# A change to a kernel

A Trainium2 kernel in Tile for eight cores. Each change is traced through the code before it is run; then its result is given, and at the end why.

## The inputs

From the reference program:

~~~python
kernel_name = 'mk_seq_postln_d1_jaxref_r8_02c4b4'
_drawn_inputs = setup_float32
def setup_float32(seed: int=0):
    np.random.seed(seed)
    _w = jnp.asarray
    def _L0_attn_setup():
        import jax, jax.numpy as jnp
        import numpy as np
        DIM = 128
        HEADS = 16
        DIM_HEAD = DIM // HEADS
        LATENT = DIM // 4
        SCALE = DIM_HEAD ** (-0.5)
        key = jax.random.key(0)
        ks = jax.random.split(key, 8)
        B, S = (2, 256)
        init = lambda k, shape, fan_in: jax.random.normal(k, shape, jnp.float32) * fan_in ** (-0.5)
        return {'x': jax.random.normal(ks[0], (B, S, DIM), jnp.float32), 'Wq': init(ks[1], (DIM, DIM), DIM), 'bq': jnp.zeros((DIM,), jnp.float32), 'Wl': init(ks[2], (DIM, LATENT), DIM), 'bl': jnp.zeros((LATENT,), jnp.float32), 'Wk': init(ks[3], (LATENT, DIM), LATENT), 'bk': jnp.zeros((DIM,), jnp.float32), 'Wv': init(ks[4], (LATENT, DIM), LATENT), 'bv': jnp.zeros((DIM,), jnp.float32), 'Wo': init(ks[5], (DIM, DIM), DIM), 'bo': jnp.zeros((DIM,), jnp.float32)}
    _L0_attn_in = _L0_attn_setup()
    def _L0_ffn_setup():
        import jax, jax.numpy as jnp
        import numpy as np
        B, L, H, E, FF, C = (4, 256, 128, 8, 512, 2)
        key = jax.random.key(0)
        ks = jax.random.split(key, 6)
        s = 0.02
        return {'x': jax.random.normal(ks[0], (B, L, H), dtype=jnp.float32), 'Wg': jax.random.normal(ks[1], (H, E), dtype=jnp.float32) * s, 'W1': jax.random.normal(ks[2], (E, H, FF), dtype=jnp.float32) * s, 'b1': jnp.zeros((E, FF), dtype=jnp.float32), 'W2': jax.random.normal(ks[3], (E, FF, H), dtype=jnp.float32) * s, 'b2': jnp.zeros((E, H), dtype=jnp.float32)}
    _L0_ffn_in = _L0_ffn_setup()
    _d = {'L0_attn_x': _L0_attn_in['x'], 'L0_attn_Wq': _L0_attn_in['Wq'], 'L0_attn_bq': _L0_attn_in['bq'], 'L0_attn_Wl': _L0_attn_in['Wl'], 'L0_attn_bl': _L0_attn_in['bl'], 'L0_attn_Wk': _L0_attn_in['Wk'], 'L0_attn_bk': _L0_attn_in['bk'], 'L0_attn_Wv': _L0_attn_in['Wv'], 'L0_attn_bv': _L0_attn_in['bv'], 'L0_attn_Wo': _L0_attn_in['Wo'], 'L0_attn_bo': _L0_attn_in['bo'], 'L0_ffn_Wg': _L0_ffn_in['Wg'], 'L0_ffn_W1': _L0_ffn_in['W1'], 'L0_ffn_b1': _L0_ffn_in['b1'], 'L0_ffn_W2': _L0_ffn_in['W2'], 'L0_ffn_b2': _L0_ffn_in['b2']}
    _x0 = _d['L0_attn_x']
    _d['L0_attn_x'] = jax.random.normal(jax.random.fold_in(jax.random.key(0), 1), (16, 256, 128), dtype=_x0.dtype)
    del _x0
    return _d
def setup_float32(seed=0):
    import zlib
    import numpy as np
    out = dict(_drawn_inputs(seed))
    spreads = {'L0_attn_bq': (0.0, 0.436),
     'L0_attn_bl': (0.0, 0.1),
     'L0_attn_bk': (0.0, 0.8),
     'L0_attn_bv': (0.0, 0.1),
     'L0_attn_bo': (0.0, 0.1),
     'L0_ffn_b1': (0.0, 0.427),
     'L0_ffn_b2': (0.0, 0.1)}
    factors = {}
    for name, (base, spread) in spreads.items():
        noise = np.random.default_rng([zlib.crc32(name.encode()), seed]).standard_normal(out[name].shape)
        drawn = base * np.exp(spread * noise) if base else spread * noise
        out[name] = jnp.asarray(drawn.astype(out[name].dtype))
    for name, factor in factors.items():
        out[name] = (out[name] * factor).astype(out[name].dtype)
    return out
def setup_inputs():
    return {k: jnp.asarray(v).astype(jnp.bfloat16) for k, v in setup_float32(0).items()}
~~~

## The kernel

This version passes the check below.

~~~python
import numpy as np
import ml_dtypes
import concourse.bass as bass
from concourse import mybir
from concourse.libnrt import CoreAddress, get_dma_mask_from_physical, logical_to_physical_core_id
BF16 = mybir.dt.bfloat16
FP16 = mybir.dt.float16
F32 = mybir.dt.float32
ALU = mybir.AluOpType
ACTF = mybir.ActivationFunctionType
AX = mybir.AxisListType
ET = mybir.EngineType
DIM = 128
NH = 16
DH = 8
LAT = 32
E = 8
FF = 512
K_SEL = 1024
EPS = 1e-5
SCALE = DH ** -0.5
NCAND = 16
NITER = 6
GROUPS = [list(range(8))]
def input_shard_spec():
    return {"L0_attn_x": (("core_a", "core_b", "hbm"), None, None)}
def _consts():
    p = np.arange(128)
    ident = np.eye(128, dtype=np.float32)
    cbf = ident.astype(ml_dtypes.bfloat16)
    cols = []
    for v in range(4):
        cols.append(((p % 32) // 8 == v).astype(np.float32))
    c = p % NCAND
    offs = [2.0 * (c + 1) / 17.0 ** (i + 1) for i in range(NITER)] + [np.zeros(128)]
    cols.append(offs[0] - 1.0)
    for i in range(NITER):
        cols.append(offs[i + 1] - offs[i])
    for i in range(NITER):
        cols += [np.full(128, 2.0 / 17.0 ** (i + 1))] * NCAND
    cf = np.stack(cols, axis=1).astype(np.float32)
    cf = np.concatenate([cf, ident], axis=1).astype(np.float32)
    c16 = (p[:, None] % NCAND == np.arange(NCAND)[None, :]).astype(np.float16)
    return cbf, np.ascontiguousarray(cf), c16
def kernel(tc, ins, outs):
    nc = tc.nc
    out = outs[0]
    x_d = ins["L0_attn_x"]
    cbf_np, cf_np, c16_np = _consts()
    cbf_d = nc.inline_tensor(cbf_np, name="k_cbf")
    cf_d = nc.inline_tensor(cf_np, name="k_cf")
    c16_d = nc.inline_tensor(c16_np, name="k_c16")
    NCF = cf_np.shape[1]
    with tc.sbuf_pool(name="w", bufs=1) as wp, tc.sbuf_pool(name="work", bufs=4) as kp, \
            tc.psum_pool(name="small", bufs=1) as smp, tc.manual_schedule(engines={ET.PE, ET.Activation, ET.DVE, ET.Pool, ET.SP}):
        a2a_in = wp.tile([128, 512], F32, name="a2a_in")
        a2a_out = wp.tile([128, 512], F32, name="a2a_out")
        tau_all = wp.tile([1, 8, 1], F32, name="tau_all")
        o_mine = [wp.tile([128, 2, 128], BF16, name=f"o_mine{b}") for b in range(2)]
        o_all = [wp.tile([128, 8, 256], BF16, name=f"o_all{b}") for b in range(2)]
        with tc.collective(replica_groups=GROUPS, shared_outs=[a2a_out[:], tau_all[:], o_all[0][:], o_all[1][:]],
                           sems=4) as cc:
            s_a2a, s_tau, *s_out = cc.sems
            x_sb = wp.tile([128, 4, 128], BF16, name="x_sb")
            cbf = wp.tile([128, 128], BF16, name="cbf")
            ident = cbf[:, 0:128]
            wl = wp.tile([128, 128], BF16, name="wl")
            wq = wp.tile([128, 128], BF16, name="wq")
            wk = wp.tile([128, 128], BF16, name="wk")
            wv = wp.tile([128, 128], BF16, name="wv")
            bl = wp.tile([128, 1], BF16, name="bl")
            bq = wp.tile([128, 1], BF16, name="bq")
            bo = wp.tile([128, 128], BF16, name="bo")
            wo = wp.tile([128, 128], BF16, name="wo")
            cf = wp.tile([128, NCF], F32, name="cf")
            m16 = wp.tile([128, NCAND], FP16, name="m16")
            wg = wp.tile([128, E], BF16, name="wg")
            wg0 = wp.tile([128, E], BF16, name="wg0")
            w1 = wp.tile([128, E, FF], BF16, name="w1")
            w10 = wp.tile([128, E, FF], BF16, name="w10")
            w2 = wp.tile([128, E, 4, 128], BF16, name="w2")
            b2z = wp.tile([128, 4, 128], BF16, name="b2z")
            dum = wp.tile([1, 8], F32, name="dum")
            onesb = wp.tile([128, 128], BF16, name="onesb")
            km = wp.tile([128, 2, 4, 256], BF16, name="km")
            nc.vector.memset(onesb[:], 1.0)
            nc.vector.memset(dum[:], 0.0)
            nc.vector.memset(wk[:], 0.0)
            nc.vector.memset(wv[:], 0.0)
            nc.vector.memset(wl[:, LAT:128], 0.0)
            nc.vector.memset(bl[:], 0.0)
            nc.vector.memset(bl[LAT:LAT + 1, :], 1.0)
            nc.vector.memset(km[:, 0], 0.0)
            def xload(eng, b):
                eng.dma_start(out=x_sb[:, 2 * b:2 * b + 2, :], in_=x_d[b].rearrange("(p i) d -> p i d", i=2))
            xload(nc.sync, 0)
            nc.scalar.dma_start(out=cbf[:], in_=cbf_d[:, :])
            nc.sync.dma_start(out=wl[:, 0:LAT], in_=ins["L0_attn_Wl"][:, :])
            nc.scalar.dma_start(out=wq[:], in_=ins["L0_attn_Wq"][:, :])
            nc.sync.dma_start(out=wk[0:LAT, :], in_=ins["L0_attn_Wk"][:, :])
            nc.scalar.dma_start(out=wk[LAT:LAT + 1, :], in_=ins["L0_attn_bk"][:].unsqueeze(0))
            nc.sync.dma_start(out=cf[:], in_=cf_d[:, :])
            xload(nc.sync, 1)
            nc.gpsimd.dma_start(out=bl[0:LAT, :], in_=ins["L0_attn_bl"][:].unsqueeze(1))
            nc.gpsimd.dma_start(out=bq[:], in_=ins["L0_attn_bq"][:].unsqueeze(1))
            nc.gpsimd.dma_start(out=wv[0:LAT, :], in_=ins["L0_attn_Wv"][:, :])
            nc.gpsimd.dma_start(out=wv[LAT:LAT + 1, :], in_=ins["L0_attn_bv"][:].unsqueeze(0))
            vmask = cf[:, 0:4]
            C0 = 4
            C1 = C0 + 1 + NITER
            C2 = C1 + NITER * NCAND
            identf = cf[:, C2:C2 + 128]
            nc.scalar.activation(dum[:], dum[:], ACTF.Exp)
            gbh = wp.tile([128, 128], BF16, name="gbh")
            gb = wp.tile([128, 4, E], F32, name="gb")
            ones_f = wp.tile([1, 128], F32, name="ones_f")
            mhalf = wp.tile([128, 4], F32, name="mhalf")
            half = wp.tile([128, 1], F32, name="half")
            latT = wp.tile([128, 512], BF16, name="latT")
            vaug = wp.tile([128, 4, NH, DH + 1], BF16, name="vaug")
            ht = wp.tile([128, 4, 128], BF16, name="ht")
            nc.vector.memset(vaug[:, :, :, DH:DH + 1], 1.0)
            nc.vector.memset(ht[:, :, 0:1], 1.0)
            nc.vector.memset(bo[:], 0.0)
            nc.vector.memset(gbh[:], 0.0)
            nc.gpsimd.memset(mhalf[:], -0.5)
            nc.gpsimd.memset(half[:], 0.5)
            nc.gpsimd.memset(km[:, 1], 0.0)
            nc.gpsimd.memset(ones_f[:], 1.0)
            nc.gpsimd.memset(b2z[:], 0.0)
            nc.gpsimd.memset(w10[0:1, :, :], 0.0)
            nc.sync.dma_start(out=wo[:], in_=ins["L0_attn_Wo"][:, :])
            nc.sync.dma_start(out=bo[0:1, :], in_=ins["L0_attn_bo"][:].unsqueeze(0))
            nc.sync.dma_start(out=m16[:], in_=c16_d[:, :])
            nc.sync.dma_start(out=wg[:], in_=ins["L0_ffn_Wg"][:, :])
            nc.sync.dma_start(out=wg0[:], in_=ins["L0_ffn_Wg"][0:1, :].broadcast_to([128, E]))
            W1 = ins["L0_ffn_W1"]
            nc.sync.dma_start(out=w1[0:1, :, :], in_=ins["L0_ffn_b1"][:, :].unsqueeze(0))
            for g in range(2):
                es = slice(4 * g, 4 * g + 4)
                nc.sync.dma_start(out=w1[1:128, es, :], in_=W1[es, 1:128, :].rearrange("e h f -> h e f"))
                nc.sync.dma_start(out=w10[1:128, es, :],
                                  in_=W1[es, 0:1, :].rearrange("e h f -> h e f").broadcast_to([127, 4, FF]))
            for g in range(2):
                es = slice(4 * g, 4 * g + 4)
                nc.sync.dma_start(out=w2[:, es], in_=ins["L0_ffn_W2"][es].rearrange("e (c p) h -> p e c h", p=128))
            for t in range(4):
                nc.sync.dma_start(out=b2z[8 * t:8 * t + 8, t, :], in_=ins["L0_ffn_b2"][:, :])
            xT = wp.tile([128, 512], BF16, name="xT")
            qT = wp.tile([128, 512], BF16, name="qT")
            qm = wp.tile([128, 2, 4, 256], BF16, name="qm")
            h_sb = wp.tile([128, 4, 128], BF16, name="h_sb")
            hT = wp.tile([128, 4, 128], BF16, name="hT")
            def tok(b):
                return slice(b * 256, (b + 1) * 256)
            def warm(n, tag):
                w_ps = smp.tile([128, 128], F32, name="w_ps", tag=tag)
                for _ in range(n):
                    nc.tensor.matmul(w_ps[:], lhsT=onesb[:], rhs=onesb[:], start=True, stop=True)
            def proj_x(b, tag):
                t_ps = smp.tile([128, 256], BF16, name="t_ps", tag=tag)
                for i in range(2):
                    nc.tensor.transpose(t_ps[:, i * 128:(i + 1) * 128], x_sb[:, 2 * b + i, :], ident)
                nc.vector.tensor_copy(xT[:, tok(b)], t_ps[:])
            def proj_lat(b, tag):
                lat_ps = smp.tile([128, 256], F32, name="lat_ps", tag=tag)
                nc.tensor.matmul(lat_ps[:], lhsT=wl[:], rhs=xT[:, tok(b)], start=True, stop=True)
                nc.vector.tensor_scalar(latT[:, tok(b)], lat_ps[:], bl[:], None, op0=ALU.add)
            def proj_q(b, dst, eng):
                nc.tensor.matmul(dst, lhsT=wq[:], rhs=xT[:, tok(b)], start=True, stop=True)
                if eng is nc.scalar:
                    nc.scalar.activation(qT[:, tok(b)], dst, ACTF.Identity, bias=bq[:])
                else:
                    nc.vector.tensor_scalar(qT[:, tok(b)], dst, bq[:], None, op0=ALU.add)
            def proj_k(b, dst):
                nc.tensor.matmul(dst, lhsT=wk[:], rhs=latT[:, tok(b)], start=True, stop=True)
            def rows_k(b, src, r, eng):
                rows = slice(32 * r, 32 * r + 32)
                if eng is nc.scalar:
                    nc.scalar.copy(km[rows, b, r, :], src[rows, :])
                else:
                    nc.vector.tensor_copy(km[rows, b, r, :], src[rows, :])
            def mask_q(b, v):
                nc.vector.tensor_scalar(qm[:, b, v, :], qT[:, tok(b)], vmask[:, v:v + 1], None, op0=ALU.mult)
            def proj_v(b, tag):
                v_ps = smp.tile([128, 2, 128], F32, name="v_ps", tag=tag)
                for i in range(2):
                    t = 2 * b + i
                    nc.tensor.matmul(v_ps[:, i, :], lhsT=latT[:, t * 128:(t + 1) * 128], rhs=wv[:],
                                     start=True, stop=True)
                nc.vector.tensor_copy(vaug[:, 2 * b:2 * b + 2, :, 0:DH],
                                      v_ps[:].rearrange("p t (h d) -> p t h d", h=NH))
            UNITS = [(b, jb, rp, vp) for b in range(2) for jb in range(2) for vp in range(2) for rp in range(2)]
            s_tiles, p_tiles, pvs = {}, {}, {}
            def scores(g):
                b, jb, rp, vp = UNITS[g]
                s_ps = bigp.tile([128, 2, 2, 256], F32, name="s_ps", tag="bg")
                s_tiles[g] = s_ps
                for ri in range(2):
                    nc.tensor.matmul(s_ps[:, ri], lhsT=km[:, b, 2 * rp + ri, jb * 128:(jb + 1) * 128],
                                     rhs=qm[:, b, 2 * vp:2 * vp + 2, :], start=True, stop=True)
            def expo(g):
                pt = kp.tile([128, 2, 2, 256], BF16, name="pt")
                p_tiles[g] = pt
                nc.scalar.activation(pt[:], s_tiles.pop(g)[:], ACTF.Exp, scale=SCALE)
            def pvmul(g):
                b, jb, rp, vp = UNITS[g]
                blk = 2 * b + jb
                first = g % 8 == 0
                if first:
                    pvs[b] = smp.tile([128, 2, NH, DH + 1], F32, name="pv", tag="B" if b == 0 else "A")
                pv, pt = pvs[b], p_tiles.pop(g)
                for ri in range(2):
                    for vi in range(2):
                        h = 4 * (2 * rp + ri) + 2 * vp + vi
                        for ib in range(2):
                            nc.tensor.matmul(pv[:, ib, h, :], lhsT=pt[:, ri, vi, ib * 128:(ib + 1) * 128],
                                             rhs=vaug[:, blk, h, :], start=first, stop=(jb == 1),
                                             skip_group_check=True)
                            first = False
            ats, ys, mvs, rss = {}, {}, {}, {}
            def att_norm(b):
                pv = pvs.pop(b)
                rec = kp.tile([128, 2, NH], F32, name="rec")
                nc.vector.reciprocal(rec[:], pv[:, :, :, DH])
                at = kp.tile([128, 2, 128], BF16, name="at")
                nc.vector.tensor_tensor(at[:].rearrange("p i (h d) -> p i h d", h=NH), pv[:, :, :, 0:DH],
                                        rec[:].unsqueeze(3).broadcast_to([128, 2, NH, DH]), op=ALU.mult)
                ats[b] = at
            def att_res(b, tag):
                y_ps = smp.tile([128, 2, 128], F32, name="y_ps", tag=tag)
                ys[b] = y_ps
                for i in range(2):
                    nc.tensor.matmul(y_ps[:, i, :], lhsT=ident, rhs=x_sb[:, 2 * b + i, :], start=(i == 0), stop=False,
                                     skip_group_check=True)
                    nc.tensor.matmul(y_ps[:, i, :], lhsT=onesb[:], rhs=bo[:], start=False, stop=False,
                                     skip_group_check=True)
            def att_T(b, tag):
                aT_ps = smp.tile([128, 2, 128], BF16, name="aT_ps", tag=tag)
                for i in range(2):
                    nc.tensor.transpose(aT_ps[:, i, :], ats[b][:, i, :], ident)
                aT = kp.tile([128, 2, 128], BF16, name="aT")
                nc.vector.tensor_copy(aT[:], aT_ps[:])
                ats[b] = aT
            def att_out(b):
                aT = ats.pop(b)
                for i in range(2):
                    nc.tensor.matmul(ys[b][:, i, :], lhsT=aT[:, i, :], rhs=wo[:], start=False, stop=True,
                                     skip_group_check=True)
            def ln_stats(src, key):
                st = kp.tile([128, 2, 6], F32, name="st")
                mv = kp.tile([128, 2, 2], F32, name="mv")
                for i in range(2):
                    nc.vector.bn_stats(st[:, i, :], src[:, i, :])
                for i in range(2):
                    nc.vector.bn_aggr(mv[:, i, :], st[:, i, :])
                ve = kp.tile([128, 2], F32, name="ve")
                nc.vector.tensor_scalar(ve[:], mv[:, :, 1], EPS, None, op0=ALU.add)
                rs = kp.tile([128, 2], F32, name="rs")
                nc.gpsimd.tensor_tensor(rs[:], ve[:], mhalf[:, 0:2], op=ALU.pow)
                mvs[key], rss[key] = mv, rs
            def att_ht(b):
                for i in range(2):
                    nc.vector.tensor_scalar(ht[:, 2 * b + i, 1:128], ys[b][:, i, 1:128], mvs[b][:, i, 0:1],
                                            rss[b][:, i:i + 1], op0=ALU.subtract, op1=ALU.mult)
            def att_h(b):
                for i in range(2):
                    nc.vector.tensor_scalar(h_sb[:, 2 * b + i, :], ys[b][:, i, :], mvs[b][:, i, 0:1],
                                            rss[b][:, i:i + 1], op0=ALU.subtract, op1=ALU.mult)
            def ht_T(b, tag):
                hT_ps = smp.tile([128, 2, 128], BF16, name="hT_ps", tag=tag)
                for i in range(2):
                    nc.tensor.transpose(hT_ps[:, i, :], ht[:, 2 * b + i, :], ident)
                nc.vector.tensor_copy(hT[:, 2 * b:2 * b + 2, :], hT_ps[:])
            hTf = hT[:].rearrange("p t k -> p (t k)")
            def logits(b, tag):
                l_ps = smp.tile([128, 256], F32, name="l_ps", tag=tag)
                nc.tensor.matmul(l_ps[:], lhsT=wgr[:].rearrange("p e c -> p (e c)"), rhs=hTf[:, tok(b)],
                                 start=True, stop=True)
                nc.vector.tensor_copy(a2a_in[:, tok(b)], l_ps[:])
            lt = wp.tile([128, 4, E], F32, name="lt")
            def logits_T(b, tag):
                lt_ps = smp.tile([128, 2, E], F32, name="lt_ps", tag=tag)
                for i in range(2):
                    t = 2 * b + i
                    nc.tensor.matmul(lt_ps[:, i, :], lhsT=a2a_in[:, t * 128:(t + 1) * 128],
                                     rhs=identf.rearrange("p (e c) -> p e c", c=NCAND)[:, :, 0],
                                     start=True, stop=True)
                nc.vector.tensor_copy(lt[:, 2 * b:2 * b + 2, :], lt_ps[:])
            wgp = wp.tile([128, E], BF16, name="wgp")
            wgr = wp.tile([128, E, NCAND], BF16, name="wgr")
            w1p = wp.tile([128, E, FF], BF16, name="w1p")
            sq = wp.tile([128, E], BF16, name="sq")
            bnd2 = wp.tile([128, 1], F32, name="bnd2")
            bnd = wp.tile([128, 1], F32, name="bnd")
            off = wp.tile([128, 1 + NITER], F32, name="off")
            stp = wp.tile([128, NITER, NCAND + 1], F32, name="stp")
            def prep_gate(tag):
                nc.vector.tensor_sub(wgp[:], wg[:], wg0[:])
                nc.vector.tensor_copy(wgr[:], wgp[:].unsqueeze(2).broadcast_to([128, E, NCAND]))
                nc.vector.tensor_mul(sq[:], wg[:], wg[:])
                nrm_ps = smp.tile([128, E], F32, name="nrm_ps", tag=tag)
                nc.tensor.matmul(nrm_ps[:], lhsT=onesb[:], rhs=sq[:], start=True, stop=True)
                nc.vector.tensor_reduce(bnd2[:], nrm_ps[:], axis=AX.X, op=ALU.max)
                nc.vector.tensor_scalar(bnd2[:], bnd2[:], 128.0 * 1.05, 1e-12, op0=ALU.mult, op1=ALU.add)
                nc.gpsimd.tensor_tensor(bnd[:], bnd2[:], half[:], op=ALU.pow)
            def prep_steps():
                nc.vector.tensor_scalar(off[:], cf[:, C0:C1], bnd[:], None, op0=ALU.mult)
                nc.vector.tensor_scalar(stp[:, :, 0:NCAND], cf[:, C1:C2].rearrange("p (i c) -> p i c", c=NCAND),
                                        bnd[:], None, op0=ALU.mult)
            def prep_w1(e):
                nc.vector.tensor_sub(w1p[:, e, :], w1[:, e, :], w10[:, e, :])
            FU = [(b, e) for b in range(2) for e in range(E)]
            u_tiles, h_tiles, y2s = {}, {}, {}
            ysb = wp.tile([128, E, 4, 128], BF16, name="ysb")
            def ffn1(f, half_):
                b, e = FU[f]
                if half_ == 0:
                    u_tiles[f] = fp.tile([128, 4, 256], F32, name="u_ps", tag="u")
                for c in (2 * half_, 2 * half_ + 1):
                    nc.tensor.matmul(u_tiles[f][:, c, :], lhsT=w1p[:, e, c * 128:(c + 1) * 128], rhs=hTf[:, tok(b)],
                                     start=True, stop=True)
            def gelu(f):
                hid = kp.tile([128, 4, 256], BF16, name="hid")
                h_tiles[f] = hid
                nc.scalar.activation(hid[:], u_tiles.pop(f)[:], ACTF.Gelu)
            def ffn2(f, i):
                b, e = FU[f]
                if i == 0:
                    y2s[f] = fp.tile([128, 2, 128], F32, name="y2", tag="y2")
                hid = h_tiles[f]
                for c in range(4):
                    nc.tensor.matmul(y2s[f][:, i, :], lhsT=hid[:, c, i * 128:(i + 1) * 128], rhs=w2[:, e, c, :],
                                     start=(c == 0), stop=(c == 3))
            def ffn_ev(f):
                b, e = FU[f]
                y2 = y2s.pop(f)
                if f in GATED:
                    for i in range(2):
                        nc.vector.tensor_scalar(ysb[:, e, 2 * b + i, :], y2[:, i, :], gb[:, 2 * b + i, e:e + 1], None,
                                                op0=ALU.mult)
                elif f % 4 == 3:
                    nc.scalar.copy(ysb[:, e, 2 * b:2 * b + 2, :], y2[:])
                else:
                    nc.vector.tensor_copy(ysb[:, e, 2 * b:2 * b + 2, :], y2[:])
            cmp = wp.tile([128, 512], FP16, name="cmp")
            srch = {}
            def search_init():
                n_ps = smp.tile([128, NCAND + 1], F32, name="n_ps", tag="B")
                nc.vector.memset(n_ps[:, NCAND:NCAND + 1], 1e9)
                srch["n"] = n_ps
                srch["cand"] = off[:, 0:1]
            def search_count(it):
                cnt = kp.tile([128, 1], FP16, name="cnt")
                with nc.allow_low_precision(reason="counts up to 512 are exact in fp16"):
                    nc.vector.tensor_scalar(cmp[:], a2a_out[:], srch["cand"], 0.0, op0=ALU.is_ge, op1=ALU.add,
                                            accum_out=cnt[:])
                srch["cnt"] = cnt
                nc.vector.tensor_add(stp[:, it, NCAND:NCAND + 1], srch["cand"], off[:, it + 1:it + 2])
            def search_sum(it):
                nc.tensor.matmul(srch["n"][:, 0:NCAND], lhsT=srch["cnt"][:].broadcast_to([128, 128]), rhs=m16[:],
                                 start=True, stop=True)
            def search_update(it):
                ge = kp.tile([128, NCAND + 1], F32, name="ge")
                cand = kp.tile([128, 1], F32, name="cand")
                nc.vector.scalar_tensor_tensor(ge[:], srch["n"][:], float(K_SEL) - 0.5, stp[:, it, :],
                                               op0=ALU.is_ge, op1=ALU.mult, accum_out=cand[:])
                srch["cand"] = cand[:]
            def search_send():
                inc = cc.remote_dma_broadcast_einops(tau_all[:], srch["cand"][0:1, :], remote_sem=s_tau,
                                                     repeat="R p f -> S p R f")
                cc.wait_inc(s_tau, inc, acquire=[tau_all[:]])
            sg = wp.tile([128, 4, E], F32, name="sg")
            gT = wp.tile([128, 128], BF16, name="gT")
            zs = {}
            def gate_sig():
                nc.scalar.activation(sg[:], lt[:], ACTF.Tanh, scale=0.5)
                nc.vector.tensor_scalar(sg[:], sg[:], 0.5, 0.5, op0=ALU.mult, op1=ALU.add)
            def gates():
                tb_ps = smp.tile([128, E], F32, name="tb_ps", tag="A")
                nc.tensor.matmul(tb_ps[:], lhsT=ones_f[:], rhs=tau_all[:].rearrange("p r f -> p (r f)"),
                                 start=True, stop=True)
                gm = wp.tile([128, 4, E], F32, name="gm")
                nc.vector.tensor_tensor(gm[:], lt[:], tb_ps[:].unsqueeze(1).broadcast_to([128, 4, E]), op=ALU.is_ge)
                nc.vector.tensor_tensor(gb[:], gm[:], sg[:], op=ALU.mult)
                nc.gpsimd.tensor_copy(gbh[:, 0:32].rearrange("p (t e) -> p t e", e=E), gb[:])
            def gates_T():
                gT_ps = smp.tile([128, 128], BF16, name="gT_ps", tag="A")
                nc.tensor.transpose(gT_ps[:], gbh[:], ident)
                nc.vector.tensor_copy(gT[:], gT_ps[:])
            dgs = {}
            def diag(t, e, eng):
                dg = dgp.tile([128, 128], BF16, name="dg", tag=f"dg{t}_{e}")
                dgs[t, e] = dg
                if eng == "v":
                    nc.vector.tensor_scalar(dg[:], ident, gb[:, t, e:e + 1], None, op0=ALU.mult)
                elif eng == "p":
                    nc.gpsimd.tensor_scalar(dg[:], ident, gb[:, t, e:e + 1], 1.0, op0=ALU.mult, op1=ALU.mult)
                else:
                    nc.scalar.activation(dg[:], ident, ACTF.Copy, scale=gb[:, t, e:e + 1])
            def comb_start(b, tag):
                z_ps = smp.tile([128, 2, 128], F32, name="z_ps", tag=tag)
                zs[b] = z_ps
                for i in range(2):
                    t = 2 * b + i
                    nc.tensor.matmul(z_ps[:, i, :], lhsT=ident, rhs=h_sb[:, t, :], start=(i == 0), stop=False,
                                     skip_group_check=True)
                    nc.tensor.matmul(z_ps[:, i, :], lhsT=gT[:], rhs=b2z[:, t, :], start=False, stop=False,
                                     skip_group_check=True)
            def comb(b, i, e, last):
                t = 2 * b + i
                lhsT = ident if 8 * b + e in GATED else dgs[t, e][:]
                nc.tensor.matmul(zs[b][:, i, :], lhsT=lhsT, rhs=ysb[:, e, t, :], start=False, stop=last,
                                 skip_group_check=True)
            def final(b):
                z = zs[b]
                for i in range(2):
                    nc.vector.tensor_scalar(o_mine[b][:, i, :], z[:, i, :], mvs[2 + b][:, i, 0:1],
                                            rss[2 + b][:, i:i + 1], op0=ALU.subtract, op1=ALU.mult)
            def phys(arm, r):
                return logical_to_physical_core_id(arm.logical - arm.logical % 8 + r, arm.node_id_4)
            def deliver():
                ov = out[:, :, :].rearrange("(r b) (p i) d -> b p r (i d)", r=8, b=2, i=2)
                for arm in tc.SwitchCoreId([ET.Pool, ET.SP, ET.Activation], n=512):
                    me = arm.logical % 8
                    if me == 0:
                        for b in range(2):
                            nc.scalar.dma_start(out=ov[b][:, 0], in_=o_mine[b][:].rearrange("p t h -> p (t h)"))
                        for b in range(2):
                            inc = sum(get_dma_mask_from_physical(phys(arm, r), phys(arm, 0)).bit_count()
                                      for r in range(1, 8))
                            cc.wait_inc(s_out[b], inc, acquire=[o_all[b][:]])
                            nc.sync.dma_start(out=ov[b][:, 1:5], in_=o_all[b][:, 1:5])
                            nc.scalar.dma_start(out=ov[b][:, 5:8], in_=o_all[b][:, 5:8])
                    else:
                        to = CoreAddress.from_physical(phys(arm, 0))
                        for b in range(2):
                            cc.remote_dma(o_all[b][:, me, :], o_mine[b][:].rearrange("p t h -> p (t h)"),
                                          remote_sem=s_out[b], pid=to.pnc, routing_id=to.rid,
                                          dma_engine_mask=get_dma_mask_from_physical(phys(arm, me), phys(arm, 0)))
            with tc.psum_pool(name="big", bufs=3) as bigp:
                warm(21, "B")
                proj_x(0, "A")
                q0 = bigp.tile([128, 256], F32, name="q0", tag="bg")
                k0 = bigp.tile([128, 256], F32, name="k0", tag="bg")
                warm(4, "B")
                proj_lat(0, "A")
                proj_q(0, q0[:], nc.scalar)
                warm(4, "B")
                proj_k(0, k0[:])
                mask_q(0, 0)
                mask_q(0, 1)
                rows_k(0, k0, 0, nc.vector)
                rows_k(0, k0, 1, nc.scalar)
                warm(9, "B")
                scores(0)
                rows_k(0, k0, 2, nc.vector)
                rows_k(0, k0, 3, nc.vector)
                proj_v(0, "A")
                scores(1)
                mask_q(0, 2)
                mask_q(0, 3)
                def side(g):
                    if g == 0:
                        proj_x(1, "A")
                    elif g == 1:
                        proj_lat(1, "A")
                    elif g == 2:
                        q1 = smp.tile([128, 256], F32, name="q1", tag="A")
                        proj_q(1, q1[:], nc.vector)
                        for v in range(4):
                            mask_q(1, v)
                    elif g == 3:
                        proj_v(1, "A")
                    elif g == 4:
                        k1 = smp.tile([128, 256], F32, name="k1", tag="A")
                        proj_k(1, k1[:])
                        for r in range(4):
                            rows_k(1, k1, r, nc.vector)
                    elif g == 6:
                        prep_gate("A")
                        prep_steps()
                    elif g == 7:
                        att_norm(0)
                    elif g == 8:
                        att_T(0, "B")
                    elif g == 9:
                        att_res(0, "B")
                        att_out(0)
                        ln_stats(ys[0], 0)
                        prep_w1(0)
                        prep_w1(1)
                        att_ht(0)
                        att_h(0)
                        prep_w1(2)
                    elif g == 13:
                        ht_T(0, "B")
                    elif g == 14:
                        logits(0, "B")
                        prep_w1(3)
                        prep_w1(4)
                def keep_warm(n):
                    w_ps = bigp.tile([128, 128], F32, name="w_ps", tag="bg")
                    for _ in range(n):
                        nc.tensor.matmul(w_ps[:], lhsT=onesb[:], rhs=onesb[:], start=True, stop=True)
                for g in range(16):
                    expo(g)
                    if g + 2 < 16:
                        scores(g + 2)
                    pvmul(g)
                    side(g)
                    if g == 14:
                        keep_warm(8)
            with tc.psum_pool(name="ffn", bufs=2, reuse_waits="tile") as fp, tc.sbuf_pool(name="dgp", bufs=1) as dgp:
                nc.scalar.activation(dum[:], dum[:], ACTF.Gelu)
                GATED = {14, 15}
                ev = []
                def at(t, fn, *a):
                    ev.append((t, len(ev), fn, a))
                T0, TF = 2.3, 1.06
                at(0, att_res, 1, "B")
                at(0, att_norm, 1)
                at(0.1, ffn1, 0, 0)
                at(0.35, ffn1, 0, 1)
                at(1.2, att_T, 1, "A")
                at(1.3, ffn1, 1, 0)
                at(1.65, att_out, 1)
                at(1.85, ffn1, 1, 1)
                at(2.0, ln_stats, ys, 1)
                at(3.5, att_ht, 1)
                at(4.25, ht_T, 1, "A")
                at(4.75, att_h, 1)
                at(4.7, logits, 1, "A")
                def send_logits():
                    inc = cc.remote_dma_broadcast_einops(a2a_out[:], a2a_in[:], remote_sem=s_a2a,
                                                         rearrange="R (S c) f -> S (R c) f")
                    cc.wait_inc(s_a2a, inc, acquire=[a2a_out[:]])
                at(5.2, send_logits)
                at(2.9, prep_w1, 5)
                at(5.45, prep_w1, 6)
                at(5.9, prep_w1, 7)
                at(5.6, logits_T, 0, "A")
                at(5.9, logits_T, 1, "A")
                at(5.3, search_init)
                at(7.5, gate_sig)
                TS, TI = 6.9, 1.47
                for it in range(NITER):
                    at(TS + TI * it, search_count, it)
                    at(TS + TI * it + .74, search_sum, it)
                    at(TS + TI * it + 1.15, search_update, it)
                TE = TS + TI * NITER
                at(TE, search_send)
                TG = TE + 1.6
                at(TG, gates)
                at(TG + .6, gates_T)
                for f in range(16):
                    base = T0 + TF * f
                    at(base - 1.0, gelu, f)
                    if f + 2 < 16:
                        at(base, ffn1, f + 2, 0)
                        at(base + .26, ffn1, f + 2, 1)
                    at(base + .53, ffn2, f, 0)
                    at(base + .79, ffn2, f, 1)
                    at(base + 1.25, ffn_ev, f)
                def diags(b, e0, e1, engs):
                    k = 0
                    for e in range(e0, e1):
                        if 8 * b + e in GATED:
                            continue
                        for i in range(2):
                            diag(2 * b + i, e, engs[k % len(engs)])
                            k += 1
                def combine(b, e0, e1):
                    for e in range(e0, e1):
                        for i in range(2):
                            comb(b, i, e, e == E - 1)
                TZ = T0 + TF * 16 + .4
                at(TG + .6, diags, 0, 0, 4, "vpv")
                at(TG + 1.0, comb_start, 0, "A")
                at(TG + 1.3, diags, 0, 4, 8, "vpv")
                at(TG + 1.5, combine, 0, 0, 4)
                at(TG + 2.1, combine, 0, 4, 8)
                at(TZ - .6, diags, 1, 0, 6, "avapav")
                at(TZ, comb_start, 1, "B")
                at(TZ + .1, combine, 1, 0, 6)
                at(TZ + .3, combine, 1, 6, 8)
                at(max(TG + 2.8, TZ), ln_stats, zs, 0)
                at(max(TG + 2.8, TZ) + 1, ln_stats, zs, 1)
                at(max(TG + 2.8, TZ) + 1.5, final, 0)
                at(max(TG + 2.8, TZ) + 2, final, 1)
                ev.sort(key=lambda q: (q[0], q[1]))
                for _, _, fn, a in ev:
                    if fn is ln_stats:
                        a = (a[0][a[1]], a[1] + (2 if a[0] is zs else 0))
                    fn(*a)
                deliver()
~~~

## The check

Each version is built for the chip and then run in the instruction-level simulator with its race detector on. The run must end, and the outputs must be finite and agree with the reference within bounds. A version can fail by a data race, a semaphore race, a deadlock, NaN or inf, wrong values, a read of memory that it has not written, or a refusal by the build. The simulator fills memory that was never written with NaN and refuses most reads of bytes that still belong to an earlier tile. Tile gives a tile its slot at its first write; tiles of one tag take their slots in the order in which the code first writes them, while other ready work may be reordered; a deadlock over slots is found when the kernel is built.

## Change 1, to the kernel above

~~~diff
--- before.py
+++ after.py
@@ -55,7 +55,7 @@
             tc.psum_pool(name="small", bufs=1) as smp, tc.manual_schedule(engines={ET.PE, ET.Activation, ET.DVE, ET.Pool, ET.SP}):
         a2a_in = wp.tile([128, 512], F32, name="a2a_in")
         a2a_out = wp.tile([128, 512], F32, name="a2a_out")
-        tau_all = wp.tile([1, 8, 1], F32, name="tau_all")
+        tau_all = wp.tile([128, 8, 1], F32, name="tau_all")
         o_mine = [wp.tile([128, 2, 128], BF16, name=f"o_mine{b}") for b in range(2)]
         o_all = [wp.tile([128, 8, 256], BF16, name=f"o_all{b}") for b in range(2)]
         with tc.collective(replica_groups=GROUPS, shared_outs=[a2a_out[:], tau_all[:], o_all[0][:], o_all[1][:]],
@@ -113,7 +113,6 @@
             nc.scalar.activation(dum[:], dum[:], ACTF.Exp)
             gbh = wp.tile([128, 128], BF16, name="gbh")
             gb = wp.tile([128, 4, E], F32, name="gb")
-            ones_f = wp.tile([1, 128], F32, name="ones_f")
             mhalf = wp.tile([128, 4], F32, name="mhalf")
             half = wp.tile([128, 1], F32, name="half")
             latT = wp.tile([128, 512], BF16, name="latT")
@@ -126,7 +125,6 @@
             nc.gpsimd.memset(mhalf[:], -0.5)
             nc.gpsimd.memset(half[:], 0.5)
             nc.gpsimd.memset(km[:, 1], 0.0)
-            nc.gpsimd.memset(ones_f[:], 1.0)
             nc.gpsimd.memset(b2z[:], 0.0)
             nc.gpsimd.memset(w10[0:1, :, :], 0.0)
             nc.sync.dma_start(out=wo[:], in_=ins["L0_attn_Wo"][:, :])
@@ -279,14 +277,13 @@
                                  start=True, stop=True)
                 nc.vector.tensor_copy(a2a_in[:, tok(b)], l_ps[:])
             lt = wp.tile([128, 4, E], F32, name="lt")
-            def logits_T(b, tag):
-                lt_ps = smp.tile([128, 2, E], F32, name="lt_ps", tag=tag)
-                for i in range(2):
-                    t = 2 * b + i
-                    nc.tensor.matmul(lt_ps[:, i, :], lhsT=a2a_in[:, t * 128:(t + 1) * 128],
+            def logits_T(tag):
+                lt_ps = smp.tile([128, 4, E], F32, name="lt_ps", tag=tag)
+                for t in range(4):
+                    nc.tensor.matmul(lt_ps[:, t, :], lhsT=a2a_in[:, t * 128:(t + 1) * 128],
                                      rhs=identf.rearrange("p (e c) -> p e c", c=NCAND)[:, :, 0],
                                      start=True, stop=True)
-                nc.vector.tensor_copy(lt[:, 2 * b:2 * b + 2, :], lt_ps[:])
+                nc.vector.tensor_copy(lt[:], lt_ps[:])
             wgp = wp.tile([128, E], BF16, name="wgp")
             wgr = wp.tile([128, E, NCAND], BF16, name="wgr")
             w1p = wp.tile([128, E, FF], BF16, name="w1p")
@@ -367,7 +364,7 @@
                                                op0=ALU.is_ge, op1=ALU.mult, accum_out=cand[:])
                 srch["cand"] = cand[:]
             def search_send():
-                inc = cc.remote_dma_broadcast_einops(tau_all[:], srch["cand"][0:1, :], remote_sem=s_tau,
+                inc = cc.remote_dma_broadcast_einops(tau_all[:], srch["cand"], remote_sem=s_tau,
                                                      repeat="R p f -> S p R f")
                 cc.wait_inc(s_tau, inc, acquire=[tau_all[:]])
             sg = wp.tile([128, 4, E], F32, name="sg")
@@ -377,11 +374,8 @@
                 nc.scalar.activation(sg[:], lt[:], ACTF.Tanh, scale=0.5)
                 nc.vector.tensor_scalar(sg[:], sg[:], 0.5, 0.5, op0=ALU.mult, op1=ALU.add)
             def gates():
-                tb_ps = smp.tile([128, E], F32, name="tb_ps", tag="A")
-                nc.tensor.matmul(tb_ps[:], lhsT=ones_f[:], rhs=tau_all[:].rearrange("p r f -> p (r f)"),
-                                 start=True, stop=True)
                 gm = wp.tile([128, 4, E], F32, name="gm")
-                nc.vector.tensor_tensor(gm[:], lt[:], tb_ps[:].unsqueeze(1).broadcast_to([128, 4, E]), op=ALU.is_ge)
+                nc.vector.tensor_tensor(gm[:], lt[:], tau_all[:].rearrange("p r f -> p (r f)").unsqueeze(1).broadcast_to([128, 4, E]), op=ALU.is_ge)
                 nc.vector.tensor_tensor(gb[:], gm[:], sg[:], op=ALU.mult)
                 nc.gpsimd.tensor_copy(gbh[:, 0:32].rearrange("p (t e) -> p t e", e=E), gb[:])
             def gates_T():
@@ -484,33 +478,25 @@
                         att_norm(0)
                     elif g == 8:
                         att_T(0, "B")
+                        prep_w1(0)
                     elif g == 9:
                         att_res(0, "B")
                         att_out(0)
                         ln_stats(ys[0], 0)
-                        prep_w1(0)
                         prep_w1(1)
+                        prep_w1(2)
                         att_ht(0)
                         att_h(0)
-                        prep_w1(2)
                     elif g == 13:
                         ht_T(0, "B")
                     elif g == 14:
                         logits(0, "B")
-                        prep_w1(3)
-                        prep_w1(4)
-                def keep_warm(n):
-                    w_ps = bigp.tile([128, 128], F32, name="w_ps", tag="bg")
-                    for _ in range(n):
-                        nc.tensor.matmul(w_ps[:], lhsT=onesb[:], rhs=onesb[:], start=True, stop=True)
                 for g in range(16):
                     expo(g)
                     if g + 2 < 16:
                         scores(g + 2)
                     pvmul(g)
                     side(g)
-                    if g == 14:
-                        keep_warm(8)
             with tc.psum_pool(name="ffn", bufs=2, reuse_waits="tile") as fp, tc.sbuf_pool(name="dgp", bufs=1) as dgp:
                 nc.scalar.activation(dum[:], dum[:], ACTF.Gelu)
                 GATED = {14, 15}
@@ -529,28 +515,29 @@
                 at(2.0, ln_stats, ys, 1)
                 at(3.5, att_ht, 1)
                 at(4.25, ht_T, 1, "A")
-                at(4.75, att_h, 1)
+                at(6.0, att_h, 1)
                 at(4.7, logits, 1, "A")
                 def send_logits():
                     inc = cc.remote_dma_broadcast_einops(a2a_out[:], a2a_in[:], remote_sem=s_a2a,
                                                          rearrange="R (S c) f -> S (R c) f")
                     cc.wait_inc(s_a2a, inc, acquire=[a2a_out[:]])
-                at(5.2, send_logits)
+                at(5.9, send_logits)
+                at(1.05, prep_w1, 3)
+                at(1.7, prep_w1, 4)
                 at(2.9, prep_w1, 5)
-                at(5.45, prep_w1, 6)
-                at(5.9, prep_w1, 7)
-                at(5.6, logits_T, 0, "A")
-                at(5.9, logits_T, 1, "A")
-                at(5.3, search_init)
-                at(7.5, gate_sig)
-                TS, TI = 6.9, 1.47
+                at(2.95, prep_w1, 6)
+                at(6.2, prep_w1, 7)
+                at(8.3, logits_T, "A")
+                at(5.95, search_init)
+                at(9.5, gate_sig)
+                TS, TI = 7.4, 1.47
                 for it in range(NITER):
                     at(TS + TI * it, search_count, it)
                     at(TS + TI * it + .74, search_sum, it)
                     at(TS + TI * it + 1.15, search_update, it)
                 TE = TS + TI * NITER
                 at(TE, search_send)
-                TG = TE + 1.6
+                TG = TE + 1.9
                 at(TG, gates)
                 at(TG + .6, gates_T)
                 for f in range(16):
~~~

### Trace

1. The hunks in order.
 - `tau_all` grows from [1, 8, 1] to [128, 8, 1] F32. It is a shared output of the collective.
 - `ones_f` and its Pool memset go.
 - `logits_T` becomes one call: `lt_ps` [128, 4, E], four matmuls, one copy to `lt`.
 - `search_send` sends all of `srch["cand"]` [128, 1] on semaphore `s_tau`.
 - `gates` loses `tb_ps` (tag "A") and its matmul; `gm` reads `tau_all` directly on DVE.
 - `side`: `prep_w1(0)` moves to g=8, 1 and 2 stay at g=9 ahead of `att_ht`, 3 and 4 leave; `keep_warm` (tag "bg") goes.
 - Event times: `att_h` 4.75→6.0, `send_logits` 5.2→5.9, `prep_w1` 3, 4, 6, 7 at 1.05, 1.7, 2.95, 6.2, `logits_T` at 8.3, `search_init` 5.3→5.95, `gate_sig` 9.5, TS 7.4, TG = TE + 1.9.

2. `tau_all` and the send. Is the source shape consistent? `cand = kp.tile([128, 1], F32, name="cand")` gives p=128, f=1. The pattern "R p f -> S p R f" puts it in [128, 8, 1] on each receiver, column R from sender R. The wait count is the returned `inc`, and `cc.wait_inc(s_tau, inc, acquire=[tau_all[:]])` precedes `gates`. Growth is 32 bytes per partition at most; no space question.

3. Do all 128 partitions hold the same threshold? `search_sum` uses `lhsT=srch["cnt"][:].broadcast_to([128, 128])`, so every row of `n` carries the same 16 counts. `cand` starts at `off[:, 0]` = (offs[0]−1)·bnd, which varies with p % 16, and each update adds `off[:, it+1]` = (offs[it+1]−offs[it])·bnd. With `[np.zeros(128)]` as the last offset the sum telescopes to −bnd plus common steps. Only fp32 rounding differs between partitions, near the final step size of 2·bnd/17^6. At worst a borderline token flips. This does not look like a value fault.

4. `gm` operands: `lt` and `tau_all` are both SBUF from partition 0, so the two inputs share their start quadrant, which is what the Trainium skill's VectorE page asks for. The broadcast is [128, 8] → [128, 4, 8]. `ones_f` has no other reader: its only use was the deleted matmul. This closes.

5. `logits_T`: 4·8 F32 = 128 bytes, inside one bank. Each matmul is complete in itself with `start=True, stop=True` on disjoint columns. Clearing bits does not clear data, as the skill's PSUM page states, so the earlier columns keep their values. `a2a_in` halves are written at g=14 and at 4.7, before 8.3. `lt` is read by `gate_sig` at 9.5 and by `gates` at 18.12. Fine.

6. `prep_w1` against `ffn1`: for f+2 the first use is at 2.3 + 1.06f.
 - e=0 is written at g=8 and used at 0.1; e=1 at g=9, used at 1.3; e=2 at g=9, used at 2.3.
 - e=3 at 1.05, used at 3.36; e=4 at 1.7, used at 4.42; e=5 at 2.9, used at 5.48.
 - e=6 at 2.95, used at 6.54; e=7 at 6.2, used at 7.6.
 Every write is traced before its read.

7. Gated experts: TE = 7.4 + 6·1.47 = 16.22, TG = 18.12. `ffn_ev(14)` comes at 2.3 + 14.84 + 1.25 = 18.39, `ffn_ev(15)` at 19.45. Both follow `gates`, so `gb` is written first. `gates` precedes `diags` at 18.72; `comb_start(0)` at 19.12 follows `gates_T` at 18.72.

8. Tag "A" (pool `small`, `bufs=1`, one slot) after the loop: pv[1] is read by `att_norm(1)` at 0; then `aT_ps` 1.2, `hT_ps` 4.25, `l_ps` 4.7, `lt_ps` 8.3, `gT_ps` 18.72, `z_ps` 19.12. Each is copied out within the function that makes it, except the last, which has no successor. No cycle here.

9. Tag "B", same single slot, after the loop: `l_ps` of `logits(0, "B")`; `y_ps` from `at(0, att_res, 1, "B")`; `n_ps` from `smp.tile([128, NCAND + 1], F32, name="n_ps", tag="B")`; `z_ps` at TZ = 19.66. When is `y_ps` last read? `ys[1]` is read by `ln_stats` at 2.0, `att_ht` at 3.5 and `att_h` through `nc.vector.tensor_scalar(h_sb[:, 2 * b + i, :], ys[b][:, i, :], ...)`, now `at(6.0, att_h, 1)`.
 The successor's first write is `nc.vector.memset(n_ps[:, NCAND:NCAND + 1], 1e9)` in `search_init`, now `at(5.95, search_init)`.
 The sort key is (time, index), so 5.95 is issued before 6.0.

10. Does the inversion matter? The memset on DVE needs slot "B", which `y_ps` occupies until both of `att_h(1)`'s reads finish. Those reads are two DVE instructions issued after the memset. `tc.manual_schedule(engines={..., ET.DVE, ...})` names DVE, so DVE's order is the code's order; the skill also describes the VectorE queue as strict FIFO. The memset waits for `att_h`, and `att_h` sits behind the memset. Before the change the order was 4.75 then 5.3, so the last read came first.

11. Could something else break the cycle? A second slot would, but the pool is `tc.psum_pool(name="small", bufs=1)`, and no other tag is used by either tile. Letting DVE take the ready `att_h` ahead of the blocked memset would, but that contradicts the manual schedule for DVE. Elsewhere in tag "B" each last read is issued before the successor's first write: `ys[0]` ends at g=9 and `ht_T(0)` starts at g=13; `n_ps` ends at 7.4 + 7.35 + 1.15 = 15.9 and `z_ps` starts at 19.66.

12. Remaining places. Removing `keep_warm` drops one "bg" tile that no one reads. At g=9 the two `prep_w1` calls ahead of `att_ht(0)` only delay DVE. `send_logits` at 5.9 follows `logits(1)` at 4.7, and the first `search_count` at 7.4 follows its wait.

13. Weighing: the threshold broadcast, the direct DVE read and the merged `logits_T` hold. The one fault is the swap of `search_init` (5.95) and `att_h(1)` (6.0) over the single slot "B" on one in-order engine. It depends on no timing, so a cycle over slots is expected when the kernel is built. The residual doubt is whether the builder may lift `att_h` over the memset.

Verdict before the run: it deadlocks (chance of passing: 8 in 100).

### Result

The version deadlocked.

~~~text
concourse.bass_interp.DeadlockException: Deadlock detected!
Tile n_ps_679 (needed by I-680, InstMemset from kernel.py::347) is waiting for a slot of tag 'B' of pool 'small' (bufs=1); all of that tag's slots are held by y_ps_568.
If the tiles on a line above must be live at the same time, raise bufs= for their tag or give some of them another tag.
Core 0, ins I-681, InstTensorScalarPtr from kernel.py::266 deadlocked waiting for instruction I-680, InstMemset from kernel.py::347 to start in instruction I-681
Core 0, ins I-682, InstTensorScalarPtr from kernel.py::266 deadlocked waiting for instruction I-681, InstTensorScalarPtr from kernel.py::266 to start in instruction I-682
Core 0, ins I-688, InstTensorTensor from kernel.py::309 deadlocked waiting for instruction I-682, InstTensorScalarPtr from kernel.py::266 to start in instruction I-688
Core 0, ins I-711, InstTensorScalarPtr from kernel.py::353 deadlocked waiting for instruction I-688, InstTensorTensor from kernel.py::309 to start in instruction I-711
Core 0, ins I-712, InstTensorTensor from kernel.py::356 deadlocked waiting for instruction I-711, InstTensorScalarPtr from kernel.py::353 to start in instruction I-712
Core 0, ins I-714, InstMatmult from kernel.py::318 deadlocked waiting for instruction I-688, InstTensorTensor from kernel.py::309 to complete in instruction I-714
Core 0, ins I-715, InstMatmult from kernel.py::318 deadlocked waiting for instruction I-688, InstTensorTensor from kernel.py::309 to complete in instruction I-715
Core 0, ins I-715, InstMatmult from kernel.py::318 deadlocked waiting for instruction I-714, InstMatmult from kernel.py::318 to start in instruction I-715
Core 0, ins I-718, InstTensorCopy from kernel.py::342 deadlocked waiting for instruction I-712, InstTensorTensor from kernel.py::356 to start in instruction I-718
Core 0, ins I-719, InstMatmult from kernel.py::318 deadlocked waiting
~~~

## Trying a fix

Steps 9 and 10 found this fault. I-680 is the `search_init` memset at line 347, needing `n_ps_679`; `y_ps_568` holds the one slot of "B". I-681 and I-682, line 266, are the reads in `att_h(1)` queued behind it on DVE. `search_init` must follow time 6.0 yet precede `search_count` at 7.4.

~~~diff
--- before.py
+++ after.py
@@ -529,5 +529,5 @@
                 at(6.2, prep_w1, 7)
                 at(8.3, logits_T, "A")
-                at(5.95, search_init)
+                at(6.05, search_init)
                 at(9.5, gate_sig)
                 TS, TI = 7.4, 1.47
~~~

At 6.05 the memset follows both reads of `y_ps` in `att_h(1)`, so the slot of "B" can be freed before DVE reaches it. `srch["cand"]` and `srch["n"]` are still set before 7.4 and 8.14. No tile or count is added, and the delayed `att_h` keeps its place. What remains is a fault that the deadlock hid, such as in the threshold broadcast over 128 partitions or the merged `logits_T`; neither shows one in the code. Chance of passing: 89 in 100.

The patched version passed the check.

The run confirms that the new order removes the deadlock, and the check found no fault behind it; the patched version was not run on a chip. The patch cures the fault and keeps `att_h` at 6.0. It gives up only the place of `search_init` ahead of `att_h(1)`. Putting `att_h` between 5.9 and 5.95 would also restore the order. The hunks passed together, so none is proven alone.

## Why change 1 failed

A new tile's first write waits until the last use of the tile that holds its slot is done. Where both are on one engine kept in code order and no other slot is free, that last use must stand ahead of the write. Here `bufs=1` leaves no other slot, `tc.manual_schedule` keeps DVE in code order, and the sort by `(q[0], q[1])` sets that order. Before the change `at(4.75, att_h, 1)` was sorted ahead of `at(5.3, search_init)`, and that order alone kept the wait for the slot out of a cycle.

On a chip. The build stops while the instructions are being ordered, so no program exists and nothing reaches a chip.

The trace in hindsight. The verdict was right. Step 10 decided it, resting on the swap of times found in step 9.

Step 9 opens the list "Tag "B", same single slot, after the loop" with "`l_ps` of `logits(0, "B")`"; that call is at `elif g == 14` in `side`, inside the loop. The list after the loop begins with `att_res(1)` at 0. In step 1, `prep_w1(2)` stays at g=9 but not "ahead of `att_ht`": it stood after `att_h` and moved up. In step 8, "Each is copied out within the function that makes it" does not fit `pv[1]`, which `pvmul` makes and `att_norm` reads. None of these slips touches the finding.

The result settles the doubt left in step 13, whether the builder "may lift `att_h` over the memset": it did not. The passing run of the patched version, which keeps the other lines of the change, supports what step 13 says of them.

To carry over. When event times of a manually scheduled kernel move, find for each tag the old tile whose slot a new tile must take. Where the old tile's last use and the new tile's first write are on one engine kept in code order, the last use must be sorted first; where they are on different engines, no chain of waits may make that last use depend on the write.
